# A change to a kernel

A Trainium2 kernel in raw Bass. Each change is traced through the code before it is run; then its result is given, and at the end why.

## The inputs

From the reference program:

~~~python
kernel_name = 'mk_xattn_ffn_d1_seqx_r4_750c02'
~~~

The reference program's inputs, by name, type and shape:

~~~text
x: float32 [16, 128, 512]
ctx_2048: float32 [16, 128, 512]
L0_xattn_w_in: float32 [384, 128]
L0_xattn_b_in: float32 [384]
L0_xattn_w_out: float32 [128, 128]
L0_xattn_b_out: float32 [128]
L0_xattn_w_ct: float32 [128, 128]
L0_xattn_b_ct: float32 [128]
L0_ffn_Wr: float32 [16, 512]
L0_ffn_bias: float32 [16]
L0_ffn_Wg: float32 [16, 512, 256]
L0_ffn_Wu: float32 [16, 512, 256]
L0_ffn_Wd: float32 [16, 256, 512]
L0_ffn_sWg: float32 [512, 256]
L0_ffn_sWu: float32 [512, 256]
L0_ffn_sWd: float32 [256, 512]
~~~

## The kernel

This version passes the check below. Parts that the changes do not touch are left out, as marked.

~~~python
from contextlib import ExitStack
import concourse.bass as bass
from concourse import mybir
F32 = mybir.dt.float32
BF16 = mybir.dt.bfloat16
FR = mybir.dt.float32r
I32 = mybir.dt.int32
ALU = mybir.AluOpType
ACT = mybir.ActivationFunctionType
AX = mybir.AxisListType
P = 128
SEQS, T = 16, 512
HEADS, D = 8, 16
LOCAL = 64
QB = T // P
EPS = 1e-5
EXPERTS, INNER = 16, 256
TOKENS = SEQS * P
GROUP = 64
SUB = P // GROUP
SLOTS = 2 * TOKENS // GROUP + EXPERTS - 1
BLOCKS = -(-SLOTS // SUB)
Q_PARTS = (0, 0, 1, 0, 1, 2)
K_PARTS = (0, 1, 0, 2, 1, 0)
STACK = 6 * D
UNITS = 2 * QB
RING = 4
WD_RING = 3
FIRST_UNIT, LAST_UNIT = -25, UNITS * (SEQS - 1) + 40
DRAIN, DRAINED = UNITS * (SEQS - 1) + 20, 6
MASKED = -1e38
C_ID, C_IOTA, C_REV, C_TILE, C_ONE, C_ROW1, C_SPARE, C_HALF, C_END = 0, 128, 256, 272, 304, 320, 321, 322, 323
B_ID, B_MASK, B_TRI, B_ONES, B_SEL, B_ZERO, B_END = 0, 128, 384, 512, 640, 896, 1152
W_Q, W_K, W_V, W_O, W_CT, W_R, W_BIAS, W_END = 0, 128, 256, 384, 640, 768, 832, 840
BQ, BK, BV0, BV1, BO, BCT, BR = range(W_BIAS, W_BIAS + 7)
TABLE = 5 * BLOCKS
class Turn:
    def __init__(self, first, trip, step):
        self.first, self.trip, self.step = first, trip, step
        self.n = first if isinstance(trip, int) and trip == 0 else trip * step + first
        self.buf = first % step
        self.round = trip + first // step
    def plus(self, d):
        return Turn(self.first + d, self.trip, self.step)
def after(eng, sem, count):
    if isinstance(count, int) and count <= 0:
        return
    eng.wait_ge(sem, count)
def at(unit, offset):
    n, rest = divmod(unit - offset, UNITS)
    return n if rest == 0 and 0 <= n < SEQS else None
def piece(unit, offset):
    n, j = divmod(unit - offset, UNITS)
    return (n, j) if 0 <= n < SEQS else None
# ... lines 55 to 57 left out
def xattn_moe_kernel(nc, x, ctx_in, const_f, const_b, w_small, w_gu, w_d, sw_gu, sw_d, out):
    es = ExitStack()
    with es:
        def sb(name, shape, dt=F32):
            return es.enter_context(nc.sbuf_tensor(name, shape, dt))
        def sem(name):
            return es.enter_context(nc.semaphore(name))
        xn_rows = nc.dram_tensor("xn_rows", (TOKENS, T), F32).ap()
        out_rows = out.rearrange("a p t -> (a p) t")
        X = sb("X", [P, SEQS, T])
# ... lines 68 to 71 left out
        cf = sb("cf", [P, C_END])
        cb = sb("cb", [P, B_END], BF16)
        logits = sb("logits", [P, SEQS, EXPERTS])
        swd = sb("swd", [P, 2, T])
        rows = sb("rows", [P, 3, T])
# ... lines 77 to 128 left out
        top = sb("top", [P, 2, SEQS])
        pick = sb("pick", [P, 2, SEQS])
        hot = sb("hot", [P, 2, SEQS, EXPERTS], BF16)
        tmp = sb("tmp", [P, SEQS, EXPERTS])
        member = sb("member", [P, SEQS, EXPERTS], BF16)
        count = sb("count", [P, 4, EXPERTS])
# ... lines 135 to 155 left out
        scratch = X[:, 0:4, :].rearrange("p a t -> p (a t)")
        hot_row = scratch[:, 0:512].bitcast(BF16).rearrange("p (q r) -> p q r", q=8)
        hot_col = scratch[:, 512:512 + 4 * TABLE].bitcast(BF16).rearrange("p (q g b) -> p q g b", q=8, g=5)
        before = scratch[:, 0:SLOTS * EXPERTS].rearrange("p (b e) -> p b e", b=SLOTS)
        table = scratch[:, 1500:1500 + TABLE]
        hot_block = scratch[:, 1750:1750 + 4 * BLOCKS].bitcast(BF16).rearrange("p (q b) -> p q b", q=8)
        bank = [es.enter_context(nc.psum_tensor(f"bank{i}", [P, 512], F32)) for i in range(8)]
# ... lines 163 to 168 left out
        max_in = [sem(f"max_in{i}") for i in range(RING)]
        xn_stored = [sem(f"xn_stored{i}") for i in range(3)]
        experts_in = sem("experts_in")
        rows_in = [sem(f"rows_in{i}") for i in range(2)]
        wd_in, wd_copied = sem("wd_in"), sem("wd_copied")
        y_stored = [sem(f"y_stored{i}") for i in range(2)]
        gathered = [sem(f"gathered{i}") for i in range(3)]
# ... lines 176 to 200 left out
        t_mm, t_ready, gu_mm, silu_ready, act_ready, at_mm, at_ready, dn_mm, y_ready = (
            sem(s) for s in ("t_mm", "t_ready", "gu_mm", "silu_ready", "act_ready", "at_mm", "at_ready",
                             "dn_mm", "y_ready"))
        route, shifted, exp_done = sem("route"), sem("shifted"), sem("exp_done")
        ranks_read, counts_read = sem("ranks_read"), sem("counts_read")
        half_ready = sem("half_ready")
        member_ready, rank_mm, hot_blocks, hot_ready, table_mm, tables_ready = (
            sem(s) for s in ("member_ready", "rank_mm", "hot_blocks", "hot_ready", "table_mm", "tables_ready"))
# ... lines 209 to 213 left out
        STACK_DMAS = 6 * 16
        DVE, PE, POOL, SP, SCALAR = (sem(f"passed_{e}") for e in ("dve", "pe", "pool", "sp", "scalar"))
# ... lines 216 to 307 left out
        def _(pool):
# ... lines 309 to 363 left out
            def step(U):
                if (n := at(U, -24)) is not None:
                    inverse_deviation(0, n, mom1, eps1, rstd1)
                    mean_shift(n)
                if (n := at(U, 30)) is not None:
                    gate(n)
                if (n := at(U, 7)) is not None:
                    split_max(n)
                if (n := at(U, 35)) is not None:
                    inverse_deviation(1, n, mom2, eps2, rstd2)
                if p := piece(U, 11):
                    cut_band(*p)
                if (n := at(U, -11)) is not None:
                    third_part(n, qres, qparts, q_p2, q_p3)
                if (n := at(U, -7)) is not None:
                    third_part(n, kres, kparts, k_p2, k_p3)
                if (n := at(U, 23)) is not None:
                    split_reciprocals(n)
                for b, unit in enumerate((-6, 2, 8, 9)):
                    if U == unit:
                        ones_rows(b)
            for U in range(FIRST_UNIT, LAST_UNIT + 1):
                step(U)
            pool.wait_ge(tables_ready, 1)
            def gather(j):
                if j < 2:
                    pool.wait_ge(t_mm, SEQS - 1 + j)
                elif j > 2:
                    pool.wait_ge(t_mm, SEQS + j - 2)
                nc.gpsimd.indirect_dma_start(
                    rows[:, j % 3, :], None, xn_rows[:, :],
                    bass.IndirectOffsetOnAxis(ap=gather_i[:, j:j + 1], axis=0),
                    bounds_check=TOKENS - 1, oob_is_err=True).then_inc(gathered[j % 3], 16)
            def add_group(j, g):
                seen = pool.value_load(order_i[0:1, SUB * j + g:SUB * j + g + 1], min_val=16, max_val=16 * BLOCKS)
                if g == 0:
                    pool.wait_ge(y_ready, SEQS + j + 1)
                    if j > 0:
                        stand(pool, POOL, added[(j - 1) % 2], seen)
# ... lines 403 to 411 left out
            AHEAD = 5
# ... lines 413 to 426 left out
        def _(pe):
# ... lines 428 to 539 left out
            def step(U):
                if p := piece(U, -1):
                    scores(*p, 0)
                if p := piece(U, 11):
                    shifted_scores(*p, 0)
                    shifted_scores(*p, 1)
                if p := piece(U, -1):
                    scores(*p, 1)
                if (p := piece(U, 14)) and p[1] % 2 == 0:
                    attend_values(p[0], p[1])
                    attend_values(p[0], p[1] + 1)
                if (n := at(U, 32)) is not None:
                    mix_channels(n)
                if (n := at(U, 8)) is not None:
                    turn_max(n)
                if (n := at(U, 1)) is not None:
                    project_v(n)
                if (n := at(U, 26)) is not None:
                    spread_reciprocals(n)
                if (n := at(U, -13)) is not None:
                    project_q(n)
                if (n := at(U, 28)) is not None:
                    project_out(n, 0)
                if (n := at(U, 29)) is not None:
                    project_out(n, 1)
                if (n := at(U, 38)) is not None:
                    turn_xn2(n)
                if (n := at(U, 39)) is not None:
                    router(n)
                if (n := at(U, -9)) is not None:
                    project_k(n)
                if U == DRAIN:
                    pe.wait_ge(rowmax, 2 * UNITS * SEQS)
                    pe.wait_ge(shared_in, 32)
                    turn_rows(Turn(0, 0, 2), True)
                if DRAIN < U <= DRAIN + 3 * DRAINED:
                    drain_shared(*divmod(U - DRAIN - 1, 3))
# ... lines 577 to 599 left out
                    last.then_inc(gu_mm, 1)
            tb, gb, ab, yb, rb = bank[0:2], bank[2:4], bank[4], bank[5:7], bank[7]
            def turn_rows(k, shared):
                if shared:
                    held = k.buf
                    pe.wait_ge(rows_in[held], 16 * (k.round + 1))
                else:
                    held = (k.n - SEQS) % 3
                    pe.wait_ge(gathered[held], 16 * ((k.n - SEQS) // 3 + 1))
                after(pe, t_ready, k.n - 1)
                for c in range(4):
                    last = nc.tensor.transpose(tb[k.buf][:, P * c:P * c + P], rows[:, held, P * c:P * c + P], ident)
                last.then_inc(t_mm, 1)
# ... lines 613 to 620 left out
            def first_expert(k):
                return pe.value_load(expert_i[0:1, bass.ds((k.n - SEQS) * SUB, 1)], min_val=0, max_val=EXPERTS - 1)
# ... lines 623 to 632 left out
            def turn_act(k):
                pe.wait_ge(act_ready, k.n + 1)
                after(pe, at_ready, k.n - 1)
                for c in range(2):
                    o = INNER * k.buf + P * c
                    last = nc.tensor.transpose(ab[:, o:o + P], act_in[:, k.buf, P * c:P * c + P], ident)
                last.then_inc(at_mm, 1)
            def down(k, out_bank=None):
                to = yb[k.buf] if out_bank is None else out_bank
                pe.wait_ge(at_ready, k.n + 1)
                after(pe, y_ready, k.n - 1)
                for c in range(2):
                    last = mm(to[:], actT[:, k.buf, c, :], swd[:, c, :], start=(c == 0), stop=(c == 1))
                last.then_inc(dn_mm, 1)
            def wd_place(k):
                return pe.value_load(place_i[0:1, (k.n - SEQS) * SUB:(k.n - SEQS) * SUB + 1], min_val=0,
                                     max_val=WD_RING - 1)
# ... lines 650 to 656 left out
                    last = mm(yb[k.buf][GROUP:P, :], actT[:, k.buf, c, GROUP:P], wd_half[:, c, :],
                              start=(c == 0), stop=(c == 1))
                last.then_inc(dn_mm, 1)
            def ranks():
                pe.wait_ge(member_ready, 1)
                tri, ones = cb[:, B_TRI:B_TRI + P], cb[:, B_ONES:B_ONES + P]
                m = member[:].rearrange("p n e -> p (n e)")
                mm(rb[:, 0:256], tri, m, start=True, stop=False)
                for t in range(SEQS - 1):
                    later = SEQS - 1 - t
                    last = mm(rb[:, 16 * (t + 1):256].rearrange("p (n e) -> p n e", e=EXPERTS), ones,
                              member[:, t:t + 1, :].to_broadcast([P, later, EXPERTS]),
                              start=False, stop=(later == 1))
                last.then_inc(rank_mm, 1)
            def counts():
                ones = cb[:, B_ONES:B_ONES + P]
                pe.wait_ge(ranks_read, 1)
                for t in range(SEQS):
                    last = mm(rb[:, 0:EXPERTS], ones, member[:, t, :], start=(t == 0), stop=(t == SEQS - 1))
                last.then_inc(rank_mm, 1)
                pe.wait_ge(counts_read, 1)
                mm(rb[:, 0:TABLE], ones, cb[:, B_ZERO:B_ZERO + TABLE], start=True,
                   stop=False).then_inc(table_mm, 1)
            def chunk(trip):
                pe.wait_ge(hot_ready, trip + 1)
                for q in range(8):
                    last = mm(rb[:, 0:TABLE], hot_row[:, q, :], hot_col[:, q, :, :].rearrange("p g b -> p (g b)"),
                              start=False, stop=False)
                last.then_inc(table_mm, 1)
            def tables():
                mm(rb[:, 0:TABLE], cb[:, B_ONES:B_ONES + P], cb[:, B_ZERO:B_ZERO + TABLE], start=False,
                   stop=True).then_inc(table_mm, 1)
            for U in range(FIRST_UNIT, LAST_UNIT + 1):
                step(U)
            pe.wait_ge(l_ready, SEQS)
            def pe_step(k):
                gate_up(k, k.plus(-1))
                turn_rows(k.plus(1), not (isinstance(k.n, int) and k.n == SEQS - 1))
                down(k.plus(-1))
            def routed_step(k, expert, place):
                routed_gate_up(k, expert)
                if k.n == SEQS:
                    down(k.plus(-1))
                else:
                    routed_down(k.plus(-1), place)
                place = wd_place(k)
                if k.n + 1 < SEQS + BLOCKS:
                    expert = first_expert(k.plus(1))
                turn_act(k)
                if k.n + 2 < SEQS + BLOCKS:
                    turn_rows(k.plus(2), False)
                return expert, place
            for k in range(DRAINED, 9):
                pe_step(Turn(k, 0, 2))
            ranks()
            pe_step(Turn(9, 0, 2))
            counts()
            for k in range(10, 12):
                pe_step(Turn(k, 0, 2))
            chunk(0)
            chunk(1)
            pe_step(Turn(12, 0, 2))
            chunk(2)
            chunk(3)
            tables()
            for k in range(13, 16):
                pe_step(Turn(k, 0, 2))
            turn_act(Turn(15, 0, 2))
            turn_rows(Turn(17, 0, 2), False)
            pe.wait_ge(experts_in, 16 * EXPERTS)
            pe.wait_ge(tables_ready, 1)
            expert = first_expert(Turn(SEQS, 0, 2))
            place = None
# ... lines 730 to 733 left out
        def _(act):
# ... lines 735 to 790 left out
            def step(U):
                if (n := at(U, 30)) is not None:
                    rectify(n)
                if (n := at(U, 39)) is not None:
                    xn2_out(n)
                if (n := at(U, -12)) is not None:
                    first_q(n)
                if (n := at(U, -11)) is not None:
                    second_q(n)
                if (n := at(U, -8)) is not None:
                    first_k(n)
                if (n := at(U, -7)) is not None:
                    second_k(n)
                if (n := at(U, 2)) is not None:
                    values_out(n)
                if (n := at(U, -21)) is not None:
                    normalise1(n)
                if (n := at(U, 21)) is not None:
                    copy_out(n, 0)
                    copy_out(n, 1)
                if p := piece(U, 11):
                    exponentials(*p)
                if U == DRAIN - 4:
                    for k in range(2):
                        act.wait_ge(xn_stored[k], 16)
                        load_rows(Turn(k, 0, 2))
                drain_shared(U - DRAIN)
            def drain_shared(i):
# ... lines 819 to 824 left out
                    rows_copy(Turn(0, 0, 2))
                if rest == 0 and 0 <= b < DRAINED:
                    rows_copy(Turn(b + 1, 0, 2))
                b, rest = divmod(i + 6, 3)
                if rest == 0 and 2 <= b <= DRAINED + 1:
                    act.wait_ge(xn_stored[b % 3], 16 * (b // 3 + 1))
                    load_rows(Turn(b, 0, 2))
                b, rest = divmod(i - 7, 3)
# ... lines 833 to 835 left out
            act.wait_ge(setup, 6)
            act.dma_start(out_rows[TOKENS:TOKENS + P, :], y_out[:, 1, :]).then_inc(spare_stored, 16)
            def load_rows(k):
                after(act, t_mm, k.n - 1)
                act.dma_start(rows[:, k.buf, :], xn_rows[bass.ds(k.n * P, P), :]).then_inc(rows_in[k.buf], 16)
            def rows_copy(k):
                act.wait_ge(t_mm, k.n + 1)
                after(act, gu_mm, k.n - 1)
                nc.scalar.copy(rowsT[:, k.buf, :, :].rearrange("p a b -> p (a b)"),
                               tb[k.buf][:]).then_inc(t_ready, 1)
# ... lines 846 to 850 left out
            def result(k):
                j = k.n - SEQS
                act.wait_ge(dn_mm, k.n + 1)
                if j < 2:
                    act.wait_ge(y_stored[j], 16 * (SEQS // 2))
                else:
                    act.wait_ge(added[j % 2], 32 * (j // 2))
                nc.scalar.activation(y_out[:, k.buf, :], yb[k.buf][:], ACT.Copy,
                                     scale=gate_of[:, j:j + 1]).then_inc(y_ready, 1)
            def silu(k):
                act.wait_ge(gu_mm, k.n + 1)
                after(act, at_mm, k.n - 1)
                nc.scalar.activation(act_in[:, k.buf, :], gb[k.buf][:, 0:INNER], ACT.Silu).then_inc(silu_ready, 1)
# ... lines 864 to 870 left out
            def step_experts(k, load, store):
                act_copy(k.plus(-1))
                rows_copy(k.plus(1))
                if load:
                    load_rows(k.plus(2))
                silu(k)
                if store:
                    store_shared(k.plus(-1))
            for b in range(3):
                act.wait_ge(xn_stored[b], 16 * len(range(b, SEQS - 1, 3)))
            for k in range(DRAINED, SEQS - 3):
                step_experts(Turn(k, 0, 2), True, True)
            act.wait_ge(xn_stored[(SEQS - 1) % 3], 16 * len(range((SEQS - 1) % 3, SEQS, 3)))
            step_experts(Turn(SEQS - 3, 0, 2), True, True)
            step_experts(Turn(14, 0, 2), False, True)
            def step_routed(k):
                silu(k)
                if k.n == SEQS:
# ... lines 889 to 917 left out
        def _(dve):
# ... lines 919 to 994 left out
            def step(U):
                if p := piece(U, -1):
                    maximum(*p, 0)
                if (n := at(U, 40)) is not None:
                    logits_out(n)
                if (n := at(U, -8)) is not None:
                    residue_k(n)
                if (n := at(U, 33)) is not None:
                    add_attention(n)
                if (n := at(U, 9)) is not None:
                    max_rows(n)
                if (n := at(U, 34)) is not None:
                    second_moments(n)
                if (n := at(U, 27)) is not None:
                    normalise_out(n)
                if (n := at(U, -12)) is not None:
                    residue_q(n)
                if (n := at(U, 36)) is not None:
                    normalise2(n)
                if (n := at(U, -25)) is not None:
                    first_moments(n)
                if (n := at(U, 23)) is not None:
                    reciprocals(n)
                if p := piece(U, -1):
                    maximum(*p, 1)
                drain_shared(U - DRAIN)
# ... lines 1021 to 1031 left out
            def link(ins):
                linked[0] += 1
                ins.then_inc(route, 1)
                dve.wait_ge(route, linked[0])
            def each(ap):
                return ap.unsqueeze(2).to_broadcast([P, SEQS, EXPERTS])
            def flat(ap):
                return ap.rearrange("p a b -> p (a b)")
            def routing_choice():
                rev = cf[:, C_REV:C_REV + EXPERTS].unsqueeze(1).to_broadcast([P, SEQS, EXPERTS])
                dve.wait_ge(l_ready, SEQS)
                link(v.tensor_reduce(pick[:, 0, :], logits[:], AX.X, ALU.max))
                v.tensor_tensor(logits[:], logits[:], each(pick[:, 0, :]), ALU.subtract).then_inc(shifted, 1)
                dve.wait_ge(exp_done, 1)
                link(v.tensor_reduce(pick[:, 0, :], logits[:], AX.X, ALU.add))
                link(v.reciprocal(pick[:, 1, :], pick[:, 0, :]))
                link(v.tensor_tensor(logits[:], logits[:], each(pick[:, 1, :]), ALU.mult))
                for k in range(2):
                    link(v.tensor_reduce(top[:, k, :], logits[:], AX.X, ALU.max))
                    link(v.tensor_tensor(tmp[:], logits[:], each(top[:, k, :]), ALU.is_equal))
                    link(v.tensor_tensor(tmp[:], tmp[:], rev, ALU.mult))
                    link(v.tensor_reduce(pick[:, k, :], tmp[:], AX.X, ALU.max))
                    link(v.tensor_tensor(hot[:, k, :, :], rev, each(pick[:, k, :]), ALU.is_equal))
                    if k == 0:
                        activate(Turn(DRAINED, 0, 2))
                    if k == 0:
                        link(v.scalar_tensor_tensor(flat(logits[:]), flat(hot[:, 0, :, :]), -2.0,
                                                    flat(logits[:]), ALU.mult, ALU.add))
                v.tensor_tensor(member[:], hot[:, 0, :, :], hot[:, 1, :, :], ALU.add).then_inc(member_ready, 1)
            def copy_ranks():
                dve.wait_ge(rank_mm, 1)
                v.tensor_copy(flat(tmp[:]), rb[:, 0:256]).then_inc(ranks_read, 1)
            def copy_counts():
                dve.wait_ge(ranks_read, 1)
                dve.wait_ge(rank_mm, 2)
                v.tensor_copy(count[:, 0, :], rb[:, 0:EXPERTS]).then_inc(counts_read, 1)
            def routing_gates():
                link(v.tensor_tensor(pick[:, 0, :], top[:, 0, :], top[:, 1, :], ALU.add))
                link(v.tensor_scalar(pick[:, 0, :], pick[:, 0, :], 1e-9, None, ALU.add))
                link(v.reciprocal(pick[:, 1, :], pick[:, 0, :]))
                link(v.tensor_tensor(top[:], top[:], pick[:, 1:2, :].to_broadcast([P, 2, SEQS]), ALU.mult))
                gates = flat(top[:])
                link(v.tensor_copy(gate_parts[:, 0, :], gates))
                link(v.tensor_tensor(gate_res[:], gates, gate_parts[:, 0, :], ALU.subtract))
                link(v.tensor_copy(gate_parts[:, 1, :], gate_res[:]))
                link(v.tensor_tensor(gate_parts[:, 2, :], gate_res[:], gate_parts[:, 1, :], ALU.subtract))
                v.tensor_copy(vals[:, :, 2:5], gate_parts[:].rearrange("p g q -> p q g"))
                v.tensor_copy(vals[:, :, 0:1], cf[:, C_TILE:C_TILE + 32].unsqueeze(2))
                link(v.tensor_copy(vals[:, :, 1:2],
                                   cf[:, C_ROW1:C_ROW1 + 1].unsqueeze(1).to_broadcast([P, 2 * SEQS, 1])))
            def routing_slots():
                dve.wait_ge(counts_read, 1)
                link(v.tensor_scalar(count_i[:], count[:, 0, :], float(GROUP - 1), None, ALU.add))
                link(v.tensor_scalar(count_i[:], count_i[:], GROUP.bit_length() - 1, None, ALU.arith_shift_right))
                link(v.tensor_copy(count[:, 1, :], count_i[:]))
                link(v.tensor_tensor_scan(count[:, 2, :], cf[:, C_ONE:C_ONE + EXPERTS], count[:, 1, :], 0.0,
                                          ALU.mult, ALU.add))
                link(v.tensor_tensor(count[:, 3, :], count[:, 2, :], count[:, 1, :], ALU.subtract))
                link(v.tensor_scalar(count[:, 3, :], count[:, 3, :], float(GROUP), None, ALU.mult))
                link(v.tensor_tensor(tmp[:], tmp[:],
                                     count[:, 3:4, :].to_broadcast([P, SEQS, EXPERTS]), ALU.add))
                for k in range(2):
                    link(v.tensor_tensor(logits[:], hot[:, k, :, :], tmp[:], ALU.mult))
                    link(v.tensor_reduce(small[:, 0, SEQS * k:SEQS * (k + 1)], logits[:], AX.X, ALU.add))
                link(v.tensor_copy(small_i[:, 0, :], small[:, 0, :]))
                link(v.tensor_scalar(small_i[:, 1, :], small_i[:, 0, :], 7, None, ALU.arith_shift_right))
                link(v.tensor_scalar(small_i[:, 0, :], small_i[:, 0, :], P - 1, None, ALU.bitwise_and))
                v.tensor_copy(small[:, 1, :], small_i[:, 1, :])
                link(v.tensor_copy(small[:, 2, :], small_i[:, 0, :]))
            def routing_blocks():
                link(v.tensor_tensor(before, cf[:, C_IOTA:C_IOTA + SLOTS].unsqueeze(2)
                                     .to_broadcast([P, SLOTS, EXPERTS]),
                                     count[:, 2:3, :].to_broadcast([P, SLOTS, EXPERTS]), ALU.is_ge))
                link(v.tensor_reduce(expert_of[:, 0:SLOTS], before, AX.X, ALU.add))
                if SLOTS < BLOCKS * SUB:
                    link(v.memset(expert_of[:, SLOTS:BLOCKS * SUB], float(EXPERTS - 1)))
                link(v.tensor_scalar(expert_of[:], expert_of[:], float(EXPERTS - 1), None, ALU.min))
                v.tensor_copy(expert_i[:], expert_of[:])
                v.tensor_scalar(need_i[:], expert_of[:], 16.0, 16.0, ALU.mult, ALU.add)
                v.tensor_scalar(last_i[:], count[:, 2, :], 1.0, None, ALU.add)
                link(v.tensor_scalar(place_i[:], expert_of[:], 11.0, None, ALU.mult))
                v.tensor_scalar(last_i[:], last_i[:], 1, None, ALU.arith_shift_right)
                link(v.tensor_scalar(place_i[:], place_i[:], 5, None, ALU.arith_shift_right))
                v.tensor_copy(count[:, 1, :], last_i[:])
                link(v.tensor_copy(order[:], place_i[:]))
                v.tensor_scalar(last_i[:], count[:, 1, :], float(SEQS), None, ALU.add)
                link(v.scalar_tensor_tensor(place_i[:], order[:], -float(WD_RING), expert_of[:], ALU.mult, ALU.add))
                place = cf[:, C_IOTA:C_IOTA + BLOCKS * SUB].rearrange("p (b s) -> p b s", s=SUB)
                order_2 = order[:].rearrange("p (b s) -> p b s", s=SUB)
                order_i2 = order_i[:].rearrange("p (b s) -> p b s", s=SUB)
                v.tensor_scalar(order_i2[:, :, 0:1], place[:, :, 0:1], 2.0, None, ALU.add)
                link(v.tensor_copy(order_i2[:, :, 1:2], place[:, :, 1:2]))
                link(v.tensor_scalar(order_i[:], order_i[:], 2, None, ALU.arith_shift_right))
                link(v.tensor_copy(order[:], order_i[:]))
                v.tensor_scalar(order_2[:, :, 0:1], order_2[:, :, 0:1], 2.0, -1.0, ALU.mult, ALU.add)
                link(v.tensor_scalar(order_2[:, :, 1:2], order_2[:, :, 1:2], 2.0, None, ALU.mult))
                link(v.tensor_tensor(expert_of[:, 0:BLOCKS * SUB - 1], expert_of[:, 1:BLOCKS * SUB],
                                     expert_of[:, 0:BLOCKS * SUB - 1], ALU.not_equal))
                link(v.tensor_tensor(order[:, 1:BLOCKS * SUB], order[:, 1:BLOCKS * SUB],
                                     expert_of[:, 0:BLOCKS * SUB - 1], ALU.mult))
                link(v.tensor_scalar(order[:], order[:], 1.0, 1.0, ALU.add, ALU.max))
                link(v.tensor_scalar(order_i[:], order[:], 16.0, None, ALU.mult))
            def routing_chunk(trip):
                dve.wait_ge(table_mm, trip + 1)
                rows_of = small[:, 2, :][:, bass.ds(trip * 8, 8)]
                blocks_of = small[:, 1, :][:, bass.ds(trip * 8, 8)]
                v.tensor_tensor(hot_row, cf[:, C_IOTA:C_IOTA + P].unsqueeze(1).to_broadcast([P, 8, P]),
                                rows_of.unsqueeze(2).to_broadcast([P, 8, P]), ALU.is_equal)
                v.tensor_tensor(hot_block, cf[:, C_IOTA:C_IOTA + BLOCKS].unsqueeze(1).to_broadcast([P, 8, BLOCKS]),
                                blocks_of.unsqueeze(2).to_broadcast([P, 8, BLOCKS]),
                                ALU.is_equal).then_inc(hot_blocks, 1)
                dve.wait_ge(hot_blocks, trip + 1)
                v.tensor_tensor(hot_col, hot_block.unsqueeze(2).to_broadcast([P, 8, 5, BLOCKS]),
                                vals[:, bass.ds(trip * 8, 8), :].unsqueeze(3).to_broadcast([P, 8, 5, BLOCKS]),
                                ALU.mult).then_inc(hot_ready, 1)
            def routing_tables():
                dve.wait_ge(table_mm, 6)
                link(v.tensor_copy(table, rb[:, 0:TABLE]))
                part = lambda g: table[:, g * BLOCKS:(g + 1) * BLOCKS]
                link(v.scalar_tensor_tensor(slot[:, 0, :], part(0), float(P), part(1), ALU.mult, ALU.add))
                link(v.tensor_scalar(slot[:, 1, :], slot[:, 0, :], 0.0, cf[:, C_SPARE:C_SPARE + 1],
                                     ALU.is_equal, ALU.mult))
                v.tensor_scalar(gather_i[:], slot[:, 0, :], -1.0, 0.0, ALU.add, ALU.max)
                v.scalar_tensor_tensor(scatter_i[:], slot[:, 0, :], -1.0, slot[:, 1, :], ALU.add, ALU.add)
                link(v.tensor_tensor(slot[:, 2, :], part(2), part(3), ALU.add))
                v.tensor_tensor(gate_of[:], slot[:, 2, :], part(4), ALU.add).then_inc(tables_ready, 1)
            def activate(k):
                dve.wait_ge(silu_ready, k.n + 1)
                v.tensor_tensor(act_in[:, k.buf, :], act_in[:, k.buf, :], gb[k.buf][:, INNER:2 * INNER],
                                ALU.mult).then_inc(act_ready, 1)
            def result(k, from_bank=None):
                bank_of = yb[k.buf] if from_bank is None else from_bank
                dve.wait_ge(dn_mm, k.n + 1)
                after(dve, y_stored[k.buf], 16 * k.round)
                v.tensor_tensor(y_out[:, k.buf, :], bank_of[:], seq(k.n), ALU.add).then_inc(y_ready, 1)
            def copy_half(k):
                e = dve.value_load(expert_i[0:1, bass.ds((k.n - SEQS) * SUB + 1, 1)], min_val=0, max_val=EXPERTS - 1)
                if k.n >= SEQS + 2:
                    dve.wait_ge(gu_mm, k.n - 1)
                else:
                    dve.wait_ge(experts_in, 16 * EXPERTS)
                v.tensor_copy(gu_half[:, k.buf, :], wgu[:, bass.ds(e * 2048, 2048)]).then_inc(half_ready, 1)
            def step_experts(k):
                activate(k)
                result(k.plus(-1))
            for U in range(FIRST_UNIT, LAST_UNIT + 1):
                step(U)
            routing_choice()
            result(Turn(DRAINED - 1, 0, 2))
            for k in range(DRAINED + 1, 9):
                step_experts(Turn(k, 0, 2))
            copy_ranks()
            step_experts(Turn(9, 0, 2))
            copy_counts()
            routing_gates()
            routing_slots()
            step_experts(Turn(10, 0, 2))
            routing_blocks()
            routing_chunk(0)
            step_experts(Turn(11, 0, 2))
            routing_chunk(1)
            routing_chunk(2)
            step_experts(Turn(12, 0, 2))
            routing_chunk(3)
            routing_tables()
            for k in range(13, 15):
                step_experts(Turn(k, 0, 2))
            dve.wait_ge(y_ready, SEQS - 4)
            dve.wait_ge(tables_ready, 1)
            copy_half(Turn(SEQS, 0, 2))
            step_experts(Turn(15, 0, 2))
            activate(Turn(SEQS, 0, 2))
            result(Turn(SEQS - 1, 0, 2))
            dve.wait_ge(y_ready, SEQS)
            copy_half(Turn(SEQS + 1, 0, 2))
            copy_half(Turn(SEQS + 2, 0, 2))
            for k in range(SEQS + 1, SEQS + BLOCKS):
                activate(Turn(k, 0, 2))
                if k + 2 < SEQS + BLOCKS:
# ... lines 1211 to 1232 left out
def kernel(**inputs):
# ... lines 1234 to 1265 left out
    args = [nc.dram_tensor(k, v.shape, mybir.dt.from_np(v.dtype), kind="ExternalInput").ap()
            for k, v in arrays.items()]
    out = nc.dram_tensor("out", (SEQS + 1, P, T), F32, kind="ExternalOutput").ap()
    xattn_moe_kernel(nc, *args, out)
    result = run_bass_kernel_spmd(nc, [arrays], core_ids=[0])
    return result.results[0]["out"][:SEQS]
~~~

## The check

Each version is built for the chip and then run in the instruction-level simulator with its race detector on. The run must end, and the outputs must be finite and agree with the reference within bounds. A version can fail by a data race, a semaphore race, a deadlock, NaN or inf, wrong values, a read of memory that it has not written, or a refusal by the build. The simulator fills memory that was never written with NaN and refuses most reads of bytes that still belong to an earlier tile.

## Change 1, to the kernel above

~~~diff
--- before.py
+++ after.py
@@ -34,6 +34,8 @@
 W_Q, W_K, W_V, W_O, W_CT, W_R, W_BIAS, W_END = 0, 128, 256, 384, 640, 768, 832, 840
 BQ, BK, BV0, BV1, BO, BCT, BR = range(W_BIAS, W_BIAS + 7)
 TABLE = 5 * BLOCKS
+AT_COUNT = SEQS * EXPERTS
+AT_TABLE = AT_COUNT + EXPERTS
 class Turn:
     def __init__(self, first, trip, step):
         self.first, self.trip, self.step = first, trip, step
@@ -156,7 +158,7 @@
         scratch = X[:, 0:4, :].rearrange("p a t -> p (a t)")
         hot_row = scratch[:, 0:512].bitcast(BF16).rearrange("p (q r) -> p q r", q=8)
         hot_col = scratch[:, 512:512 + 4 * TABLE].bitcast(BF16).rearrange("p (q g b) -> p q g b", q=8, g=5)
-        before = scratch[:, 0:SLOTS * EXPERTS].rearrange("p (b e) -> p b e", b=SLOTS)
+        before = X[:, 4:7, :].rearrange("p a t -> p (a t)")[:, 0:SLOTS * EXPERTS].rearrange("p (b e) -> p b e", b=SLOTS)
         table = scratch[:, 1500:1500 + TABLE]
         hot_block = scratch[:, 1750:1750 + 4 * BLOCKS].bitcast(BF16).rearrange("p (q b) -> p q b", q=8)
         bank = [es.enter_context(nc.psum_tensor(f"bank{i}", [P, 512], F32)) for i in range(8)]
@@ -169,7 +171,7 @@
         max_in = [sem(f"max_in{i}") for i in range(RING)]
         xn_stored = [sem(f"xn_stored{i}") for i in range(3)]
         experts_in = sem("experts_in")
-        rows_in = [sem(f"rows_in{i}") for i in range(2)]
+        rows_in = [sem(f"rows_in{i}") for i in range(3)]
         wd_in, wd_copied = sem("wd_in"), sem("wd_copied")
         y_stored = [sem(f"y_stored{i}") for i in range(2)]
         gathered = [sem(f"gathered{i}") for i in range(3)]
@@ -202,7 +204,6 @@
             sem(s) for s in ("t_mm", "t_ready", "gu_mm", "silu_ready", "act_ready", "at_mm", "at_ready",
                              "dn_mm", "y_ready"))
         route, shifted, exp_done = sem("route"), sem("shifted"), sem("exp_done")
-        ranks_read, counts_read = sem("ranks_read"), sem("counts_read")
         half_ready = sem("half_ready")
         member_ready, rank_mm, hot_blocks, hot_ready, table_mm, tables_ready = (
             sem(s) for s in ("member_ready", "rank_mm", "hot_blocks", "hot_ready", "table_mm", "tables_ready"))
@@ -386,14 +387,12 @@
                 step(U)
             pool.wait_ge(tables_ready, 1)
             def gather(j):
-                if j < 2:
-                    pool.wait_ge(t_mm, SEQS - 1 + j)
-                elif j > 2:
-                    pool.wait_ge(t_mm, SEQS + j - 2)
+                held = (SEQS + j) % 3
+                pool.wait_ge(t_mm, SEQS + j - 2)
                 nc.gpsimd.indirect_dma_start(
-                    rows[:, j % 3, :], None, xn_rows[:, :],
+                    rows[:, held, :], None, xn_rows[:, :],
                     bass.IndirectOffsetOnAxis(ap=gather_i[:, j:j + 1], axis=0),
-                    bounds_check=TOKENS - 1, oob_is_err=True).then_inc(gathered[j % 3], 16)
+                    bounds_check=TOKENS - 1, oob_is_err=True).then_inc(gathered[held], 16)
             def add_group(j, g):
                 seen = pool.value_load(order_i[0:1, SUB * j + g:SUB * j + g + 1], min_val=16, max_val=16 * BLOCKS)
                 if g == 0:
@@ -600,11 +599,10 @@
                     last.then_inc(gu_mm, 1)
             tb, gb, ab, yb, rb = bank[0:2], bank[2:4], bank[4], bank[5:7], bank[7]
             def turn_rows(k, shared):
+                held = k.n % 3
                 if shared:
-                    held = k.buf
-                    pe.wait_ge(rows_in[held], 16 * (k.round + 1))
+                    pe.wait_ge(rows_in[held], 16 * (k.n // 3 + 1))
                 else:
-                    held = (k.n - SEQS) % 3
                     pe.wait_ge(gathered[held], 16 * ((k.n - SEQS) // 3 + 1))
                 after(pe, t_ready, k.n - 1)
                 for c in range(4):
@@ -657,34 +655,28 @@
                     last = mm(yb[k.buf][GROUP:P, :], actT[:, k.buf, c, GROUP:P], wd_half[:, c, :],
                               start=(c == 0), stop=(c == 1))
                 last.then_inc(dn_mm, 1)
-            def ranks():
+            def ranks_and_counts():
                 pe.wait_ge(member_ready, 1)
                 tri, ones = cb[:, B_TRI:B_TRI + P], cb[:, B_ONES:B_ONES + P]
                 m = member[:].rearrange("p n e -> p (n e)")
                 mm(rb[:, 0:256], tri, m, start=True, stop=False)
                 for t in range(SEQS - 1):
                     later = SEQS - 1 - t
-                    last = mm(rb[:, 16 * (t + 1):256].rearrange("p (n e) -> p n e", e=EXPERTS), ones,
-                              member[:, t:t + 1, :].to_broadcast([P, later, EXPERTS]),
-                              start=False, stop=(later == 1))
+                    mm(rb[:, 16 * (t + 1):256].rearrange("p (n e) -> p n e", e=EXPERTS), ones,
+                       member[:, t:t + 1, :].to_broadcast([P, later, EXPERTS]), start=False, stop=(later == 1))
+                for t in range(SEQS):
+                    last = mm(rb[:, AT_COUNT:AT_TABLE], ones, member[:, t, :], start=(t == 0), stop=(t == SEQS - 1))
                 last.then_inc(rank_mm, 1)
-            def counts():
-                ones = cb[:, B_ONES:B_ONES + P]
-                pe.wait_ge(ranks_read, 1)
-                for t in range(SEQS):
-                    last = mm(rb[:, 0:EXPERTS], ones, member[:, t, :], start=(t == 0), stop=(t == SEQS - 1))
-                last.then_inc(rank_mm, 1)
-                pe.wait_ge(counts_read, 1)
-                mm(rb[:, 0:TABLE], ones, cb[:, B_ZERO:B_ZERO + TABLE], start=True,
+                mm(rb[:, AT_TABLE:AT_TABLE + TABLE], ones, cb[:, B_ZERO:B_ZERO + TABLE], start=True,
                    stop=False).then_inc(table_mm, 1)
             def chunk(trip):
                 pe.wait_ge(hot_ready, trip + 1)
                 for q in range(8):
-                    last = mm(rb[:, 0:TABLE], hot_row[:, q, :], hot_col[:, q, :, :].rearrange("p g b -> p (g b)"),
+                    last = mm(rb[:, AT_TABLE:AT_TABLE + TABLE], hot_row[:, q, :], hot_col[:, q, :, :].rearrange("p g b -> p (g b)"),
                               start=False, stop=False)
                 last.then_inc(table_mm, 1)
             def tables():
-                mm(rb[:, 0:TABLE], cb[:, B_ONES:B_ONES + P], cb[:, B_ZERO:B_ZERO + TABLE], start=False,
+                mm(rb[:, AT_TABLE:AT_TABLE + TABLE], cb[:, B_ONES:B_ONES + P], cb[:, B_ZERO:B_ZERO + TABLE], start=False,
                    stop=True).then_inc(table_mm, 1)
             for U in range(FIRST_UNIT, LAST_UNIT + 1):
                 step(U)
@@ -695,9 +687,7 @@
                 down(k.plus(-1))
             def routed_step(k, expert, place):
                 routed_gate_up(k, expert)
-                if k.n == SEQS:
-                    down(k.plus(-1))
-                else:
+                if k.n > SEQS:
                     routed_down(k.plus(-1), place)
                 place = wd_place(k)
                 if k.n + 1 < SEQS + BLOCKS:
@@ -706,23 +696,24 @@
                 if k.n + 2 < SEQS + BLOCKS:
                     turn_rows(k.plus(2), False)
                 return expert, place
-            for k in range(DRAINED, 9):
-                pe_step(Turn(k, 0, 2))
-            ranks()
-            pe_step(Turn(9, 0, 2))
-            counts()
-            for k in range(10, 12):
-                pe_step(Turn(k, 0, 2))
+            pe_step(Turn(DRAINED, 0, 2))
+            pe_step(Turn(DRAINED + 1, 0, 2))
+            ranks_and_counts()
+            pe_step(Turn(DRAINED + 2, 0, 2))
+            pe_step(Turn(DRAINED + 3, 0, 2))
             chunk(0)
+            pe_step(Turn(DRAINED + 4, 0, 2))
             chunk(1)
-            pe_step(Turn(12, 0, 2))
+            pe_step(Turn(DRAINED + 5, 0, 2))
             chunk(2)
+            pe_step(Turn(DRAINED + 6, 0, 2))
             chunk(3)
             tables()
-            for k in range(13, 16):
+            for k in range(DRAINED + 7, SEQS):
                 pe_step(Turn(k, 0, 2))
-            turn_act(Turn(15, 0, 2))
-            turn_rows(Turn(17, 0, 2), False)
+            turn_act(Turn(SEQS - 1, 0, 2))
+            turn_rows(Turn(SEQS + 1, 0, 2), False)
+            down(Turn(SEQS - 1, 0, 2))
             pe.wait_ge(experts_in, 16 * EXPERTS)
             pe.wait_ge(tables_ready, 1)
             expert = first_expert(Turn(SEQS, 0, 2))
@@ -811,7 +802,7 @@
                 if p := piece(U, 11):
                     exponentials(*p)
                 if U == DRAIN - 4:
-                    for k in range(2):
+                    for k in range(3):
                         act.wait_ge(xn_stored[k], 16)
                         load_rows(Turn(k, 0, 2))
                 drain_shared(U - DRAIN)
@@ -825,8 +816,8 @@
                     rows_copy(Turn(0, 0, 2))
                 if rest == 0 and 0 <= b < DRAINED:
                     rows_copy(Turn(b + 1, 0, 2))
-                b, rest = divmod(i + 6, 3)
-                if rest == 0 and 2 <= b <= DRAINED + 1:
+                b, rest = divmod(i + 9, 3)
+                if rest == 0 and 3 <= b <= DRAINED + 2:
                     act.wait_ge(xn_stored[b % 3], 16 * (b // 3 + 1))
                     load_rows(Turn(b, 0, 2))
                 b, rest = divmod(i - 7, 3)
@@ -836,8 +827,8 @@
             act.wait_ge(setup, 6)
             act.dma_start(out_rows[TOKENS:TOKENS + P, :], y_out[:, 1, :]).then_inc(spare_stored, 16)
             def load_rows(k):
-                after(act, t_mm, k.n - 1)
-                act.dma_start(rows[:, k.buf, :], xn_rows[bass.ds(k.n * P, P), :]).then_inc(rows_in[k.buf], 16)
+                after(act, t_mm, k.n - 2)
+                act.dma_start(rows[:, k.n % 3, :], xn_rows[bass.ds(k.n * P, P), :]).then_inc(rows_in[k.n % 3], 16)
             def rows_copy(k):
                 act.wait_ge(t_mm, k.n + 1)
                 after(act, gu_mm, k.n - 1)
@@ -872,17 +863,18 @@
                 act_copy(k.plus(-1))
                 rows_copy(k.plus(1))
                 if load:
-                    load_rows(k.plus(2))
+                    load_rows(k.plus(3))
                 silu(k)
                 if store:
                     store_shared(k.plus(-1))
             for b in range(3):
                 act.wait_ge(xn_stored[b], 16 * len(range(b, SEQS - 1, 3)))
-            for k in range(DRAINED, SEQS - 3):
+            for k in range(DRAINED, SEQS - 4):
                 step_experts(Turn(k, 0, 2), True, True)
             act.wait_ge(xn_stored[(SEQS - 1) % 3], 16 * len(range((SEQS - 1) % 3, SEQS, 3)))
-            step_experts(Turn(SEQS - 3, 0, 2), True, True)
-            step_experts(Turn(14, 0, 2), False, True)
+            step_experts(Turn(SEQS - 4, 0, 2), True, True)
+            for k in range(SEQS - 3, SEQS - 1):
+                step_experts(Turn(k, 0, 2), False, True)
             def step_routed(k):
                 silu(k)
                 if k.n == SEQS:
@@ -1037,8 +1029,9 @@
                 return ap.unsqueeze(2).to_broadcast([P, SEQS, EXPERTS])
             def flat(ap):
                 return ap.rearrange("p a b -> p (a b)")
-            def routing_choice():
-                rev = cf[:, C_REV:C_REV + EXPERTS].unsqueeze(1).to_broadcast([P, SEQS, EXPERTS])
+            def rev():
+                return cf[:, C_REV:C_REV + EXPERTS].unsqueeze(1).to_broadcast([P, SEQS, EXPERTS])
+            def softmax():
                 dve.wait_ge(l_ready, SEQS)
                 link(v.tensor_reduce(pick[:, 0, :], logits[:], AX.X, ALU.max))
                 v.tensor_tensor(logits[:], logits[:], each(pick[:, 0, :]), ALU.subtract).then_inc(shifted, 1)
@@ -1046,25 +1039,21 @@
                 link(v.tensor_reduce(pick[:, 0, :], logits[:], AX.X, ALU.add))
                 link(v.reciprocal(pick[:, 1, :], pick[:, 0, :]))
                 link(v.tensor_tensor(logits[:], logits[:], each(pick[:, 1, :]), ALU.mult))
-                for k in range(2):
-                    link(v.tensor_reduce(top[:, k, :], logits[:], AX.X, ALU.max))
-                    link(v.tensor_tensor(tmp[:], logits[:], each(top[:, k, :]), ALU.is_equal))
-                    link(v.tensor_tensor(tmp[:], tmp[:], rev, ALU.mult))
-                    link(v.tensor_reduce(pick[:, k, :], tmp[:], AX.X, ALU.max))
-                    link(v.tensor_tensor(hot[:, k, :, :], rev, each(pick[:, k, :]), ALU.is_equal))
-                    if k == 0:
-                        activate(Turn(DRAINED, 0, 2))
-                    if k == 0:
-                        link(v.scalar_tensor_tensor(flat(logits[:]), flat(hot[:, 0, :, :]), -2.0,
-                                                    flat(logits[:]), ALU.mult, ALU.add))
+            def choice(k):
+                link(v.tensor_reduce(top[:, k, :], logits[:], AX.X, ALU.max))
+                link(v.tensor_tensor(tmp[:], logits[:], each(top[:, k, :]), ALU.is_equal))
+                link(v.tensor_tensor(tmp[:], tmp[:], rev(), ALU.mult))
+                link(v.tensor_reduce(pick[:, k, :], tmp[:], AX.X, ALU.max))
+                link(v.tensor_tensor(hot[:, k, :, :], rev(), each(pick[:, k, :]), ALU.is_equal))
+            def without_first():
+                link(v.scalar_tensor_tensor(flat(logits[:]), flat(hot[:, 0, :, :]), -2.0,
+                                            flat(logits[:]), ALU.mult, ALU.add))
+            def members():
                 v.tensor_tensor(member[:], hot[:, 0, :, :], hot[:, 1, :, :], ALU.add).then_inc(member_ready, 1)
-            def copy_ranks():
+            def copy_ranks_and_counts():
                 dve.wait_ge(rank_mm, 1)
-                v.tensor_copy(flat(tmp[:]), rb[:, 0:256]).then_inc(ranks_read, 1)
-            def copy_counts():
-                dve.wait_ge(ranks_read, 1)
-                dve.wait_ge(rank_mm, 2)
-                v.tensor_copy(count[:, 0, :], rb[:, 0:EXPERTS]).then_inc(counts_read, 1)
+                v.tensor_copy(count[:, 0, :], rb[:, AT_COUNT:AT_TABLE])
+                link(v.tensor_copy(flat(tmp[:]), rb[:, 0:AT_COUNT]))
             def routing_gates():
                 link(v.tensor_tensor(pick[:, 0, :], top[:, 0, :], top[:, 1, :], ALU.add))
                 link(v.tensor_scalar(pick[:, 0, :], pick[:, 0, :], 1e-9, None, ALU.add))
@@ -1079,8 +1068,7 @@
                 v.tensor_copy(vals[:, :, 0:1], cf[:, C_TILE:C_TILE + 32].unsqueeze(2))
                 link(v.tensor_copy(vals[:, :, 1:2],
                                    cf[:, C_ROW1:C_ROW1 + 1].unsqueeze(1).to_broadcast([P, 2 * SEQS, 1])))
-            def routing_slots():
-                dve.wait_ge(counts_read, 1)
+            def expert_starts():
                 link(v.tensor_scalar(count_i[:], count[:, 0, :], float(GROUP - 1), None, ALU.add))
                 link(v.tensor_scalar(count_i[:], count_i[:], GROUP.bit_length() - 1, None, ALU.arith_shift_right))
                 link(v.tensor_copy(count[:, 1, :], count_i[:]))
@@ -1090,6 +1078,7 @@
                 link(v.tensor_scalar(count[:, 3, :], count[:, 3, :], float(GROUP), None, ALU.mult))
                 link(v.tensor_tensor(tmp[:], tmp[:],
                                      count[:, 3:4, :].to_broadcast([P, SEQS, EXPERTS]), ALU.add))
+            def slots():
                 for k in range(2):
                     link(v.tensor_tensor(logits[:], hot[:, k, :, :], tmp[:], ALU.mult))
                     link(v.tensor_reduce(small[:, 0, SEQS * k:SEQS * (k + 1)], logits[:], AX.X, ALU.add))
@@ -1098,7 +1087,7 @@
                 link(v.tensor_scalar(small_i[:, 0, :], small_i[:, 0, :], P - 1, None, ALU.bitwise_and))
                 v.tensor_copy(small[:, 1, :], small_i[:, 1, :])
                 link(v.tensor_copy(small[:, 2, :], small_i[:, 0, :]))
-            def routing_blocks():
+            def group_experts():
                 link(v.tensor_tensor(before, cf[:, C_IOTA:C_IOTA + SLOTS].unsqueeze(2)
                                      .to_broadcast([P, SLOTS, EXPERTS]),
                                      count[:, 2:3, :].to_broadcast([P, SLOTS, EXPERTS]), ALU.is_ge))
@@ -1109,6 +1098,7 @@
                 v.tensor_copy(expert_i[:], expert_of[:])
                 v.tensor_scalar(need_i[:], expert_of[:], 16.0, 16.0, ALU.mult, ALU.add)
                 v.tensor_scalar(last_i[:], count[:, 2, :], 1.0, None, ALU.add)
+            def places_and_orders():
                 link(v.tensor_scalar(place_i[:], expert_of[:], 11.0, None, ALU.mult))
                 v.tensor_scalar(last_i[:], last_i[:], 1, None, ALU.arith_shift_right)
                 link(v.tensor_scalar(place_i[:], place_i[:], 5, None, ALU.arith_shift_right))
@@ -1146,7 +1136,7 @@
                                 ALU.mult).then_inc(hot_ready, 1)
             def routing_tables():
                 dve.wait_ge(table_mm, 6)
-                link(v.tensor_copy(table, rb[:, 0:TABLE]))
+                link(v.tensor_copy(table, rb[:, AT_TABLE:AT_TABLE + TABLE]))
                 part = lambda g: table[:, g * BLOCKS:(g + 1) * BLOCKS]
                 link(v.scalar_tensor_tensor(slot[:, 0, :], part(0), float(P), part(1), ALU.mult, ALU.add))
                 link(v.tensor_scalar(slot[:, 1, :], slot[:, 0, :], 0.0, cf[:, C_SPARE:C_SPARE + 1],
@@ -1176,34 +1166,48 @@
                 result(k.plus(-1))
             for U in range(FIRST_UNIT, LAST_UNIT + 1):
                 step(U)
-            routing_choice()
+            softmax()
+            choice(0)
+            activate(Turn(DRAINED, 0, 2))
+            without_first()
             result(Turn(DRAINED - 1, 0, 2))
-            for k in range(DRAINED + 1, 9):
-                step_experts(Turn(k, 0, 2))
-            copy_ranks()
-            step_experts(Turn(9, 0, 2))
-            copy_counts()
+            choice(1)
+            members()
+            activate(Turn(DRAINED + 1, 0, 2))
             routing_gates()
-            routing_slots()
-            step_experts(Turn(10, 0, 2))
-            routing_blocks()
+            result(Turn(DRAINED, 0, 2))
+            copy_ranks_and_counts()
+            expert_starts()
+            activate(Turn(DRAINED + 2, 0, 2))
+            result(Turn(DRAINED + 1, 0, 2))
+            slots()
             routing_chunk(0)
-            step_experts(Turn(11, 0, 2))
+            activate(Turn(DRAINED + 3, 0, 2))
+            result(Turn(DRAINED + 2, 0, 2))
             routing_chunk(1)
+            activate(Turn(DRAINED + 4, 0, 2))
+            result(Turn(DRAINED + 3, 0, 2))
             routing_chunk(2)
-            step_experts(Turn(12, 0, 2))
+            group_experts()
+            activate(Turn(DRAINED + 5, 0, 2))
+            result(Turn(DRAINED + 4, 0, 2))
             routing_chunk(3)
+            activate(Turn(DRAINED + 6, 0, 2))
+            result(Turn(DRAINED + 5, 0, 2))
+            places_and_orders()
             routing_tables()
-            for k in range(13, 15):
-                step_experts(Turn(k, 0, 2))
-            dve.wait_ge(y_ready, SEQS - 4)
-            dve.wait_ge(tables_ready, 1)
-            copy_half(Turn(SEQS, 0, 2))
-            step_experts(Turn(15, 0, 2))
-            activate(Turn(SEQS, 0, 2))
+            activate(Turn(DRAINED + 7, 0, 2))
+            result(Turn(DRAINED + 6, 0, 2))
+            for k in range(DRAINED + 8, SEQS):
+                activate(Turn(k, 0, 2))
+                result(Turn(k - 1, 0, 2))
+                if k == SEQS - 2:
+                    dve.wait_ge(y_ready, SEQS - 4)
+                    copy_half(Turn(SEQS, 0, 2))
             result(Turn(SEQS - 1, 0, 2))
             dve.wait_ge(y_ready, SEQS)
             copy_half(Turn(SEQS + 1, 0, 2))
+            activate(Turn(SEQS, 0, 2))
             copy_half(Turn(SEQS + 2, 0, 2))
             for k in range(SEQS + 1, SEQS + BLOCKS):
                 activate(Turn(k, 0, 2))
~~~

### Trace

1. The hunks in order.
- Constants: `AT_COUNT` = 256, `AT_TABLE` = 272. With SLOTS = 79, BLOCKS = 40 and TABLE = 200, the table ends at column 472 of 512.
- `before` moves to `X[:, 4:7, :]`, 1264 of 1536 columns.
- `rows_in` has three semaphores; `ranks_read` and `counts_read` are removed.
- `gather`: slot `(SEQS + j) % 3`, wait `t_mm >= 14 + j`.
- `turn_rows`: slot `k.n % 3`, new `rows_in` count.
- `ranks_and_counts`: ranks, counts and table opener go to `rb` = `bank[7]` with no wait between them; `chunk` and `tables` move to columns 272:472.
- PE order: `down(15)` leaves `routed_step`; routing calls move earlier.
- ACT: three loads up front, loads three turns ahead, `load_rows` waits `t_mm >= n - 2`.
- DVE: routing functions are split, reads of `rb` move, and the order is rewritten.

2. The ring of three rows. Does a load overwrite a slot that is still being transposed? `turn_rows(n)` raises `t_mm` to n + 1. The previous user of slot n % 3 is turn n - 3, which is done at n - 2, and `after(act, t_mm, k.n - 2)` asks for exactly that. Turn 3 waits for 1, turn 9 for 7, turn 15 for 13. The loads cover turns 0 to 2 up front, 3 to 8 in the drain, 9 to 14 for k = 6..11 and 15 at k = 12. `rows_in` counts match: turn 15 is the sixth load of slot 0 and PE waits 16 * 6 = 96.

3. Gathers. j = 0 writes slot 1, last read by turn 13 (`t_mm` 14), and waits 14. j = 2 writes slot 0, last read by turn 15, and waits 16. j = 39 writes slot 55 % 3 = 1 and waits 53, the count after turn 52. On PE, turn 16 waits `gathered[1] >= 16` and turn 19 waits `gathered[1] >= 32`. Both agree with the increments.

4. Written-bits in `rb`. Do three groups in one bank spoil each other? The Trainium skill's page "PSUM — Partial Sum Buffer" states that a first matmul clears the bits of the whole bank but leaves the data readable. The rank group ends before the count group's `start=(t == 0)`, and the count group ends before the table opener. `chunk` then accumulates on 272:472, whose bits the opener set. The values survive.

5. Access to `bank[7]` by two engines. PE issues:
 `last.then_inc(rank_mm, 1)`
 `mm(rb[:, AT_TABLE:AT_TABLE + TABLE], ones, ..., start=True, stop=False).then_inc(table_mm, 1)`
 DVE issues:
 `dve.wait_ge(rank_mm, 1)`
 `v.tensor_copy(count[:, 0, :], rb[:, AT_COUNT:AT_TABLE])`
 `link(v.tensor_copy(flat(tmp[:]), rb[:, 0:AT_COUNT]))`
 Is the opener ordered against these two reads? `rank_mm` is raised by the last count matmul, and the opener comes one instruction later.
 - PE side: the old `pe.wait_ge(counts_read, 1)` stood before the opener and is gone. In `ranks_and_counts` the opener's only preceding wait is `member_ready`, raised before the reads.
 - DVE side: the first wait on `table_mm` is in `routing_chunk(0)`, after the copies.

6. Could an indirect chain close it? Before the copies DVE runs `activate(7)` and `result(6)`. `result(6)` waits `dn_mm >= 7`, raised by `down(6)` inside `pe_step(7)`, which precedes `ranks_and_counts`. `activate(7)` waits `silu_ready >= 8`, which follows `gu_mm >= 8`, also from `pe_step(7)`. `result(6)` also waits `y_stored[0] >= 48`, from `store_shared(4)`, which is earlier still. Nothing DVE waits on comes from a PE instruction after the opener. The write to columns 272:472 and the reads of 0:272 are disjoint in bytes but lie in one bank on all four quadrants. The same skill page says two engines on one bank and quadrant collide even at different columns, and that guarding must go by bank. The opener's start also clears bits over the region being read. The pair is unordered on every schedule: a PSUM bank conflict.

7. Later uses of `rb`. `chunk(0)` waits `hot_ready >= 1`, raised in `routing_chunk(0)` after the linked copy, so chunks stand behind the reads. `routing_tables` waits `table_mm >= 6` = opener + 4 chunks + `tables`. These are closed by their waits.

8. Scratch in `X`. `result(k)` reads `seq(k.n)`, whose definition is left out. `routing_chunk(0)` writes within `X[:, 0:4]` after `result(7)`. `group_experts` writes `X[:, 4:7]` after `result(9)`; results 4 to 6 are many links earlier. `before` no longer overlaps `hot_row`, which PE still reads in `chunk(2)`, so the move removes that hazard.

9. DVE neighbours.
 - The unlinked copy into `count[:, 0, :]` is followed by a linked copy before `expert_starts` reads it.
 - `routing_gates` overwrites `pick` after `choice(1)` has linked its last read.
 - `last_i`, written at the end of `group_experts`, is next read after several semaphore waits and a link.
 - The removed `dve.wait_ge(tables_ready, 1)` stood before `copy_half(16)`, whose `value_load` reads `expert_i`. That tile is written in `group_experts` and many links follow, the later instructions completing behind it on the FIFO queue.

10. Cycles of waits. `gate_up`, `act_copy` and `drain_shared` are left out.
 - PE `chunk(0)` follows `pe_step(9)`. DVE reaches `routing_chunk(0)` after `activate(8)` and `result(7)`, fed by `pe_step(8)`.
 - `routing_chunk(1)` needs `table_mm >= 2` from `chunk(0)`. `pe_step(9)` runs `down(8)`, which needs `y_ready >= 7`, given by `result(6)`.
 - `routing_tables` follows `result(11)`, fed by `pe_step(12)`; `chunk(3)` and `tables` need only `hot_ready >= 4`.
 - At the tail, `pe_step(15)` turns row 16 after gather 0, which needs `tables_ready`, raised earlier.
 - `result(15)` now precedes `activate(16)`, and `down(15)` now precedes the routed steps. It needs `at_ready >= 16` from ACT and follows `turn_rows(17)`, which needs `t_ready >= 16`. The ACT lines for those turns are left out. The printed lines form no cycle.

11. Weighing. The row ring, the gathers, the accumulation bits and the scratch all close. The one open pair is the table opener against the copies in `copy_ranks_and_counts`, in `bank[7]`. It is unordered on every schedule and is met right after `pe_step(7)`, before the tail whose ACT order is not printed. The forecast is a data race, a PSUM bank conflict between that PE write and the DVE reads.

Verdict before the run: it fails with a data race (chance of passing: 22 in 100).

### Result

The version failed with a data race.

~~~text
PsumBankConflict: PSUM bank conflict (core 0): DVE READ(bank7) and the earlier PE WRITE(bank7) both use PSUM bank 7, partitions 0-31, and nothing orders them: the earlier instruction is PE instruction #1988 and engine DVE is only synchronized with PE instructions through #1987.
Prior Instruction I-6256 :  PE Matmult out=[dt.float32@bank7_set+272:[[512, 128], [1, 200]]] in=[dt.bfloat16@cb_set+896:[[1152, 128], [1, 200]], dt.bfloat16@cb_set+512:[[1152, 128], [1, 128]]] start_tensor_calc=True stop_tensor_calc=False tile_size=(128, 128) tile_position=(0, 0)  update:S[table_mm]++1
Current Instruction I-14074 : DVE TensorCopy wait:S[rank_mm]>=1 out=[dt.float32@count_set:[[64, 128], [1, 16]]] in=[dt.float32@bank7_set+256:[[512, 128], [1, 16]]] 
~~~

## Trying a fix

Steps 5 and 6 found it: PE #1988 is the `table_mm` opener on `bank7` from column 272, while DVE's copy of columns 256:272 is ordered only through #1987, which raised `rank_mm`. The reads need `table_mm >= 1`, which the opener already signals; no new semaphore is needed.

~~~diff
--- before.py
+++ after.py
@@ -1053,4 +1053,5 @@
             def copy_ranks_and_counts():
                 dve.wait_ge(rank_mm, 1)
+                dve.wait_ge(table_mm, 1)
                 v.tensor_copy(count[:, 0, :], rb[:, AT_COUNT:AT_TABLE])
                 link(v.tensor_copy(flat(tmp[:]), rb[:, 0:AT_COUNT]))
~~~

Both copies now follow the opener, and `chunk(0)` still waits for `hot_ready`, raised behind them. The opener waits for nothing after `member_ready`, so no cycle arises. Its start clears bits, not the rank and count data. Reading columns beside an open group is the new risk; the tail, where `down(15)` moved ahead of `routed_gate_up(16)` against left-out ACT lines, could hide a deadlock. Passing is still likelier. Chance of passing: 79 in 100.

The patched version passed the check.

The run confirms that the added wait orders both copies behind the opener; the patched version was not run on a chip. It cures the fault, because `table_mm` is raised on the opener itself. It gives up only the overlap of the opener with the copies. `dve.wait_ge(rank_mm, 1)` stays and is now implied. The forecast's possible deadlock in the tail was a guess at left-out ACT lines; the passing run showed none.

## Why change 1 failed

The rule comes from the Trainium skill's page "PSUM — Partial Sum Buffer": two engines on one bank and quadrant need ordering even at disjoint columns. In the original kernel `pe.wait_ge(counts_read, 1)` held the opener back until the counts had been copied. In the changed kernel the copy of `rb[:, 0:AT_COUNT]` stands behind the same `dve.wait_ge(rank_mm, 1)` as the copy that the message names, and was exposed in the same way.

A chip is exposed too: by that page, an overlap raises `PSUM_COLLISION` (status 1004) and can give wrong read data. Whether the two overlap in time on a chip is not run.

The trace in hindsight. Steps 5 and 6 decided it.

Step 10 is partly false: "The ACT lines for those turns are left out". `t_ready >= 16` comes from the printed `rows_copy(k.plus(1))` at k = 14; the source of `at_ready >= 16` is unprinted.

Step 6 leaned on the left-out `gate_up` and `store_shared`, step 8 on `seq`, step 10 on `act_copy`. The message bears out the missing order of step 6. The patched version leaves the row ring, the gathers, the accumulation groups, the moved `before` and the tail order as they were, and it passed, which supports steps 2, 3, 4, 8, 9 and 10 for the simulator. The trace named no second fault, and none showed.

To carry over. When several results are packed into one PSUM bank and the semaphores between them are removed, check every matmul issued after the one that carries the reader's semaphore. If it writes the same bank and quadrant, even at other columns, it must be ordered against the read.
